# A change to a kernel

A Trainium2 kernel in raw Bass. Each change is traced through the code before it is run; then its result is given, and at the end why.

## The inputs

The reference program's inputs, by name, type and shape:

~~~text
L0_attn_a_x: float32 [2, 1024, 128]
L0_attn_a_Wq_w: float32 [128, 128]
L0_attn_a_Wq_b: float32 [128]
L0_attn_a_Wk_w: float32 [128, 128]
L0_attn_a_Wk_b: float32 [128]
L0_attn_a_Wv_w: float32 [128, 128]
L0_attn_a_Wv_b: float32 [128]
L0_attn_a_Wo_w: float32 [128, 128]
L0_attn_a_Wo_b: float32 [128]
L0_attn_b_norm_weight: float32 [128]
L0_attn_b_w_q: float32 [128, 128]
L0_attn_b_w_k: float32 [128, 128]
L0_attn_b_w_v: float32 [128, 128]
L0_attn_b_w_f: float32 [128, 128]
L0_attn_b_gnorm_weight: float32 [128]
L0_attn_b_w_o: float32 [128, 128]
L0_ffn_Wqkv: float32 [6, 128, 3072]
L0_ffn_q_scale: float32 [6, 64]
L0_ffn_k_scale: float32 [6, 64]
L0_ffn_Wo: float32 [6, 1024, 128]
L0_ffn_ln_g: float32 [6, 128]
L0_ffn_ln_b: float32 [6, 128]
L0_ffn_W1: float32 [6, 128, 682]
L0_ffn_b1: float32 [6, 682]
L0_ffn_W2: float32 [6, 341, 128]
L0_ffn_b2: float32 [6, 128]
~~~

## The kernel

This version passes the check below. Parts that the changes do not touch are left out, as marked.

~~~python
from contextlib import ExitStack
import concourse.bass as bass
from concourse import mybir
F32 = mybir.dt.float32
BF16 = mybir.dt.bfloat16
F32R = mybir.dt.float32r
ALU = mybir.AluOpType
ACT = mybir.ActivationFunctionType
AX = mybir.AxisListType
P = 128
B, T, D = 2, 1024, 128
N = B * T
CH = 512
# ... lines 14 to 17 left out
DEPTH, HEADS, DH, WIN = 6, 16, 64, 32
INNER = HEADS * DH
PAIRS = HEADS // 2
BLK = 64
NB = CH // BLK
KEYS = BLK + WIN
QK_SCALE = 8.0
FI = int(D * 4 * 2 / 3)
FT = -(-FI // P)
# ... lines 27 to 32 left out
NL = len(LV)
NE = NL - 1
CM = NE + 2
TU = 2
# ... lines 37 to 39 left out
SS_SCALE = 2.0 ** 16
SS_EPS = 1e-24 * SS_SCALE
SS_BACK = 8 * 0.6931471805599453
ONE = 1
def pipelined(eng, per, count, lag, slot, peel_last=False):
    def run(it, first=False, end=False):
        for j in range(lag if end else per):
            def unit(k, j=j):
                back, jj = divmod(j - k, per)
                if (first and back < 0) or (end and back >= 0):
                    return None
                return it + back, jj
# ... lines 52 to 59 left out
def hybrid_kernel(nc, w, c, out):
    ctx = ExitStack()
    scope = [ctx]
    def sb(name, shape, dt=F32):
        return scope[0].enter_context(nc.sbuf_tensor(name, shape, dt))
    def sem(name):
        return ctx.enter_context(nc.semaphore(name))
# ... lines 67 to 73 stand in the diff
        ident = sb("ident", [P, P])
        identb = sb("identb", [P, P], BF16)
        jmean = sb("jmean", [P, P])
        cen = sb("cen", [P, NC, CH])
        sqr = sb("sqr", [P, NC, CH])
        rstd = sb("rstd", [P, NC, CH])
        const_ld = sem("const_ld")
# ... lines 81 to 83 left out
        def cs(k):
            return slice(k * CH, (k + 1) * CH)
# ... lines 86 to 94 left out
        def ln_act(act, n, after=None):
# ... lines 96 to 123 left out
        ln_eps = sb("ln_eps", [P, 1])
        ss_eps = sb("ss_eps", [P, 1])
        ss_back = sb("ss_back", [P, 1])
# ... lines 127 to 139 left out
        def x_copies(act):
            for k in range(NC):
                act.wait_ge(tin_mm, k + 1)
                act.activation(xT[:, cs(k)], bank[k][:, :], ACT.Copy).then_inc(tin_cp, 1)
            act.wait_ge(eps_set, 3)
        def eps_values(dve):
            dve.memset(ln_eps[:, :], LN_EPS).then_inc(eps_set, 1)
            dve.memset(ss_eps[:, :], SS_EPS).then_inc(eps_set, 1)
            dve.memset(ss_back[:, :], SS_BACK).then_inc(eps_set, 1)
        def x_ready(pe, k):
            pe.wait_ge(tin_cp, k + 1)
# ... lines 151 to 157 stand in the diff
        stack(1, 3, *common)
        out_mm, out_cp, out_st = sem("out_mm"), sem("out_cp"), sem("out_st")
        with ExitStack() as inner:
            scope[0] = inner
            otok = sb("otok", [P, N // P, D])
            with nc.Block() as block:
                @block.tensor
# ... lines 165 to 184 left out
def stage_a(nc, w, c, sem, bank, wide, xT, y, ident, identb, ln_pe, ln_act, ln_dve, cs, ln_call, cen, sqr, rstd,
# ... lines 186 to 196 left out
    def step_at(x):
        m, i = divmod(x, STEPS)
        c_, j = (0, i) if i < 4 else (1, i - 4)
        q0 = max(P * j, CH * c_)
        return m, c_, j, q0, CH * (c_ + 1)
    def is_diag(x):
        _, c_, j, _, _ = step_at(x)
# ... lines 204 to 233 left out
    with ExitStack() as st:
# ... lines 235 to 238 left out
        bias = sb("a_bias", [P, 4])
# ... lines 240 to 252 left out
        oT = sb("a_oT", [P, T])
# ... lines 254 to 265 left out
        st_mm, exp_done, mask_done, pv_mm, oz_cp = (sem("a_st_mm"), sem("a_exp_done"), sem("a_mask_done"),
                                                    sem("a_pv_mm"), sem("a_oz_cp"))
# ... lines 268 to 281 left out
        with nc.Block() as block:
# ... lines 283 to 345 left out
                def values(x):
                    m, c_, j, q0, q1 = step_at(x)
                    b, qd = divmod(m, 4)
                    if j == 0:
                        pe.wait_ge(oz_cp, 2 * m + c_)
                    if is_diag(x):
                        pe.wait_ge(mask_done, diags_before(x) + 1)
                    else:
                        pe.wait_ge(exp_done, 4 * x + 4)
                    for e in range(4):
                        t = pe.matmul(bank[3][32 * e:32 * e + 32, q0 - CH * c_:CH], vz[:, QB * b + j, 4 * qd + e, :],
                                      pT[:, x % 3, e, 0:q1 - q0], start=(j == 0), stop=(q1 - q0 == P),
                                      skip_group_check=True)
                    t.then_inc(pv_mm, 1)
# ... lines 360 to 484 left out
            def _(dve):
# ... lines 486 to 494 left out
                for g in range(GS):
                    for t in turns(g):
# ... lines 497 to 519 left out
                        elif kind == "out":
# ... lines 521 to 526 left out
                            dve.tensor_tensor(dst.rearrange("p t (e r) -> p t e r", r=HD), r[:, :, :, 0:HD],
                                              rs[:, i, :, :].rearrange("p t (e a) -> p t e a", a=1).broadcast_to([P, 4, 4, HD]),
                                              ALU.mult).then_inc(wide_done, 1)
                        elif kind == "heads":
                            if n:
                                dve.wait_ge(wide_mm, place["proj", n - 1, 0] + 1)
                            dve.tensor_scalar(oT[:, :], o[:, :], bias[:, 2:3], None, ALU.add).then_inc(wide_done, 1)
                        else:
                            xs = xT[:, n * T:(n + 1) * T]
                            dve.scalar_tensor_tensor(out=xs, in0=o[:, :], scalar=bias[:, 3:4], in1=xs,
                                                     op0=ALU.add, op1=ALU.add).then_inc(wide_done, 1)
# ... lines 538 to 548 stand in the diff
            return st.enter_context(nc.sbuf_tensor(f"b{rep}_{name}", shape, dt))
        PAD = BLK
        xs = sb("xs", [P, N])
        rot = sb("rot", [P, 4, T])
        band = sb("band", [P, 2, 4 * KEYS], BF16)
        head_of = sb("head_of", [P, 32])
        take = sb("take", [P, 4, P], F32R)
        minus_hi = sb("minus_hi", [P, 1])
        wqkv = sb("wqkv", [P, 3, PAIRS, P])
        wo = sb("wo", [P, PAIRS, P])
        qks = sb("qks", [P, 2, DEPTH])
        lng = sb("lng", [P, 2])
        w1 = sb("w1", [P, 2, FT * P])
        w2 = sb("w2", [P, FT, P])
        b1 = sb("b1", [P, 2, FT])
        b2 = sb("b2", [P, 1])
        sq = sb("sq", [P, 4, CH])
        rn = sb("rn", [P, CH])
        rhi = sb("rhi", [P, CH], F32R)
        rsp = sb("rsp", [P, CH], F32R)
        roll = sb("roll", [P, 12 * CH + PAD + T])
        prc = roll[:, 0:8 * CH].rearrange("p (r i c) -> p r i c", r=4, i=2)
        prs = roll[:, 8 * CH:12 * CH].rearrange("p (r i c) -> p r i c", r=2, i=2)
        kr = roll[:, 12 * CH:12 * CH + PAD + T]
        sws = sb("sws", [P, 2, 2, CH])
        va = sb("va", [P, 2, 2, 1 + 2 * CH // P, P])
        vs = sb("vs", [P, 2, 2, 2 * CH // P, P])
        prob = sb("prob", [P, 4, NB, P])
        nmx = sb("nmx", [P, 2, NB])
# ... lines 578 to 580 left out
        oT = sb("oT", [P, 2, CH])
        hid = sb("hid", [P, FT, CH])
        fin, gel = cen[:, 0, :], cen[:, 1:1 + FT, :]
        fsq, frs = sqr[:, 2, :], sqr[:, 3, :]
        L0 = DEPTH * rep
        FIRST = 2
        PER = 2 * 2 * PAIRS
        HALF = PER // 2
        FLAG = HALF + 3
        FSTEPS = 6
        LAG = 5
        ZERO = 8
        def two_runs(first, second):
            return bass.AP(roll[:, :].tensor, first, [roll[:, :].ap[0], [second - first, 2], [1, CH]])
        def um(u):
            return PER * (L0 + u[0]) + u[1], u[1] % 4
        def twos(u):
            return PER // 2 * (L0 + u[0]) + u[1] // 2
        def fours(u):
            return PER // 4 * (L0 + u[0]) + u[1] // 4
        def group(u):
            return u[1] // 4 % 2, u[1] % 4 // 2, u[1] % 2
        def pair(u):
            return u[1] % HALF // 2
        def chunk(u):
            return 2 * (u[1] // HALF) + u[1] % 2
        def ending(u):
            return isinstance(u[0], int) and u[0] == DEPTH - 1 and u[1] >= HALF
        def ffn(u):
            if u is None or ending(u) or u[1] % HALF >= 2 * FSTEPS:
                return None, None, None
            which, step = divmod(u[1] % HALF, FSTEPS)
            k = 2 * (u[1] // HALF) + which
            return step, k, NC * (L0 + u[0]) + k
        def ffn_out(u):
            if u is None or ending(u) or u[1] % HALF not in (FSTEPS, 2 * FSTEPS):
                return None, None
            k = 2 * (u[1] // HALF) + u[1] % HALF // FSTEPS - 1
            return k, NC * (L0 + u[0]) + k
        UALL, CEND = PER * (L0 + DEPTH), NC * (L0 + DEPTH - 1) + 2
# ... lines 621 to 628 stand in the diff
            lo = k * CH + (k * CH % T == 0)
            return ((xs[0:BLK, cs(k)], y[0:BLK, cs(k)]),
                    (xs[BLK:P, lo:(k + 1) * CH], y[BLK:P, lo - 1:(k + 1) * CH - 1]))
        with nc.Block() as block:
            @block.sync
            def _(sp):
# ... lines 635 to 654 left out
                def slot(j, unit, sp=sp):
                    a, b, e = unit(0), unit(1), unit(5)
                    if e and closes(e) and not ending(e):
                        C = NC * (L0 + e[0]) + chunk(e)
# ... lines 659 to 662 left out
                    if b:
                        U, r = um(b)
# ... lines 665 to 675 left out
                    if e:
                        U, r = um(e)
# ... lines 678 to 700 left out
                    if a:
                        U, r = um(a)
# ... lines 703 to 710 left out
                    ok, OC = ffn_out(g)
# ... lines 712 to 718 left out
            def _(pool):
                if rep == 0:
                    for s in S.values():
                        pool.sem_inc(s, ONE)
                for t in (w1[:, :, :], w2[:, :, :], b1[:, :, :], kr[:, 0:PAD], va[:, :, :, 0, :], prob[:, :, :, 0:P - KEYS]):
                    pool.memset(t, 0.0).then_inc(S["zeroed"], 1)
                pool.wait_ge(S["zeroed"], ONE + ZERO * rep + 6)
                for b in range(B):
# ... lines 727 to 743 stand in the diff
                        pool.wait_ge(S["f_gelu"], ONE + C + 1)
                        pool.tensor_tensor(hid[:, :, :], hid[:, :, :], gel, ALU.mult).then_inc(S["f_hid"], 1)
                pipelined(pool, PER, DEPTH, LAG, slot)
            @block.tensor
            def _(pe):
                ln_pe(pe, ln_call, lambda k: xT[:, cs(k)])
                pe.wait_ge(S["const_ld"], ONE + 80 * (rep + 1))
                pe.wait_ge(S["take_set"], ONE + rep + 1)
                def key_bank_free(u, pe=pe):
                    step, k, C = ffn(u)
                    if step == 0:
                        pe.wait_ge(S["f_cen"], ONE + C + 1)
                    elif step == 1:
# ... lines 757 to 782 stand in the diff
                    for o, e in ((0, 0), (1, 1), (1, 0), (0, 1)):
                        es = slice(e * DH, (e + 1) * DH)
                        pe.matmul(wide[0][o * BLK:(o + 1) * BLK, e * CH:e * CH + 4 * KEYS], identb[es, es],
                                  band[es, 1 if o or kb % 2 else 0, :], start=True, stop=False, skip_group_check=True)
                def values(d, h, pe=pe):
                    UD, kd = um(d)
# ... lines 789 to 795 stand in the diff
                            n = 2 * (2 * h + m) + o
# ... lines 797 to 826 stand in the diff
                        W = wqkv[:, :, pair(a), :]
                        X = xs[:, cs(k)]
                        if isinstance(a[0], int) and a[0] == 0:
                            pe.wait_ge(S["wqkv_ld"], ONE + 16 * (PAIRS * L0 + (FIRST if j < 2 * FIRST else PAIRS)))
                        elif j < HALF and r == 0:
                            pe.wait_ge(S["wqkv_ld"], ONE + 16 * (PAIRS * (L0 + a[0]) + pair(a) + 2))
                        if j % HALF < 2:
                            pe.wait_ge(S["xin_done"], ONE + 16 * (8 * (L0 + a[0]) + 2 * (k + 1)))
# ... lines 835 to 862 stand in the diff
                        p0 = pair(a) - r // 2
                        for t in range(2):
                            at = (2 * (j // HALF) + r // 2) * CH + (2 * (r % 2) + t) * P
# ... lines 866 to 920 stand in the diff
                pe.wait_ge(S["pt_cp"], ONE + 2 * UALL)
                pe.wait_ge(S["o_cp"], ONE + UALL)
                pe.wait_ge(S["y_done"], ONE + CEND)
                pe.wait_ge(S["y_add"], ONE + UALL)
                for n in range(2):
                    pe.wait_ge(S["f_in"], ONE + CEND + n + 1)
                    for i in range(FT):
                        if n == 0 and i == 2:
                            pe.wait_ge(S["f_cen"], ONE + CEND + 1)
# ... lines 930 to 940 left out
                pe.wait_ge(S["f_gcp"], ONE + FT * CEND + FT)
                pe.wait_ge(S["f_acp"], ONE + FT * CEND + FT)
                for n in range(2):
                    pe.wait_ge(S["f_hid"], ONE + CEND + n + 1)
                    for i in range(FT):
                        m = pe.matmul(bank[end_out[n]], w2[:, i, :], end_hid[n][:, i, :], start=(i == 0), stop=(i == FT - 1))
                    m.then_inc(S["f_out"], 1)
            @block.scalar
            def _(act):
# ... lines 950 to 1030 stand in the diff
                    act.wait_ge(S["va_mm"], ONE + UALL)
                    for to, frm in shifted(2 + n):
                        act.activation(to, frm, ACT.Copy).then_inc(S["fin_done"], 16)
                def last_square(n, act=act):
                    act.wait_ge(S["f_cen"], ONE + CEND + n + 1)
                    act.activation(end_fsq[n], end_fin[n], ACT.Square).then_inc(S["f_sq"], 1)
                def last_rstd(n, act=act):
                    act.wait_ge(S["f_var"], ONE + CEND + n + 1)
                    act.activation(end_frs[n], bank[end_var[n]], ACT.Ln, bias=ln_eps[:, 0:1]).then_inc(S["f_lnv"], 1)
# ... lines 1040 to 1067 left out
            def _(dve):
# ... lines 1069 to 1075 left out
                dve.tensor_copy(take[:, :, :], prs[:, 0, 0, :].rearrange("p (s f) -> p s f", s=4)).then_inc(S["take_set"], 1)
                dve.wait_ge(norm_done, NC * (ln_call + 1))
                dve.wait_ge(S["take_set"], ONE + rep + 1)
                dve.wait_ge(S["ld"], ONE + 64 * (rep + 1))
                def products(U, r, a, i, done, dve=dve):
                    t = slice((r % 2) * CH, (r % 2 + 1) * CH)
                    scale = qks[:, i, a[0]:a[0] + 1] if isinstance(a[0], int) else qks[:, i, bass.ds(a[0], 1)]
                    both = bank[i][:, :].rearrange("p (a c) -> p a c", a=1).broadcast_to([P, 2, CH])
# ... lines 1084 to 1147 stand in the diff
                        dve.wait_ge(S["y_done"], ONE + CEND - 1 + k)
                    else:
                        dve.wait_ge(S["y_add"], ONE + UALL - 3 + k)
                    dve.tensor_tensor(xT[:, cs(k)], xT[:, cs(k)], y[:, cs(k)], ALU.add).then_inc(S["x_done"], 1)
                def last_cen(n, dve=dve):
                    dve.wait_ge(S["f_mean"], ONE + CEND + n + 1)
                    dve.tensor_tensor(end_fin[n], xs[:, cs(2 + n)], bank[end_mean[n]], ALU.subtract).then_inc(S["f_cen"], 1)
# ... lines 1155 to 1160 left out
                    dve.tensor_scalar(end_hid[n][:, i, :], bank[end_a[n][i]], b1[:, 0, i:i + 1], None, ALU.add).then_inc(S["f_acp"], 1)
# ... lines 1162 to 1164 left out
                    dve.tensor_tensor(end_hid[n], end_hid[n], end_gel[n], ALU.mult).then_inc(S["f_hid"], 1)
# ... lines 1166 to 1188 left out
def stage_c(nc, w, c, sem, ps, bank, xT, y, ident, jmean, ln_eps, cen, sqr, rstd, ln_pe, ln_act, ln_dve, norm_done, cs, ln_call):
    with ExitStack() as st:
        def sb(name, shape, dt=F32):
            return st.enter_context(nc.sbuf_tensor("c_" + name, shape, dt))
# ... lines 1193 to 1208 left out
        oT = sb("oT", [P, N])
# ... lines 1210 to 1213 left out
        W = sb("W", [P, 2, NL, TU, D])
# ... lines 1215 to 1390 left out
        pt_mm, pt_cp, zi_mm, zi_cp, wi_exp = sem("c_pt_mm"), sem("c_pt_cp"), sem("c_zi_mm"), sem("c_zi_cp"), sem("c_wi_exp")
# ... lines 1392 to 1400 left out
        def chunk(u, t, i):
            g = (TU * u + t) * 2 + i
            return g // CB, g % CB
# ... lines 1404 to 1429 left out
                def turn(u, l, at):
                    for t in range(TU):
                        m = pe.transpose(by_half(ps[:, at:at + UW], t), W[:, u % 2, l, t, :], ident[:, :])
                    return m
# ... lines 1434 to 1515 left out
                def values(u):
                    pe.wait_ge(bl_done, u + 1)
                    for t in range(TU):
                        for i in range(2):
                            b, g = chunk(u, t, i)
                            at = (i * TU + t) * CK
                            for h in range(HG):
                                m = pe.matmul(bank[5][head(h), at:at + CK], H[head(h), b, DG:2 * DG, g],
                                              pi[head(h), u % 2, at:at + CK], start=True, stop=True)
                    m.then_inc(oi_mm, 1)
                    pe.wait_ge(bt_done, u + 1)
                    pe.wait_ge(t2_cp, min(u + 3, UN))
                    pe.wait_ge(pt_cp, min(u + 2, UN))
                    for i in range(2):
                        for t in range(TU):
                            for h in range(HG):
                                m = pe.matmul(bank[6 + i][head(h), t * CK:(t + 1) * CK], kv[half(i), TU * u + t, 1, head(h)],
                                              bT[half(i), h, t * CK:(t + 1) * CK], start=True, stop=True)
                    m.then_inc(oo_mm, 1)
# ... lines 1535 to 1614 left out
                def values(u):
                    act.wait_ge(oi_mm, u + 1)
                    if u >= 1:
                        act.wait_ge(o_add, u)
                    act.activation(oi[:, :], bank[5][:, 0:UW], ACT.Copy).then_inc(oi_cp, 1)
# ... lines 1620 to 1723 left out
                def values(u):
                    dve.wait_ge(oo_mm, u + 1)
                    dve.wait_ge(oi_cp, u + 1)
                    dve.tensor_tensor(oT[:, cols(u)].rearrange("p (t i x) -> p i t x", t=TU, i=2),
                                      ps[:, 6 * CH:8 * CH].rearrange("p (i c) -> p i c", i=2)[:, :, 0:P].rearrange("p i (t x) -> p i t x", t=TU),
                                      oi[:, :].rearrange("p (i t x) -> p i t x", t=TU, i=2), ALU.add).then_inc(o_add, 1)
# ... lines 1730 to 1836 left out
    scale = base[None, :].astype(np.float64) ** power[:, None]
    scale = np.concatenate([scale, scale], -1)
# ... lines 1839 to 1853 left out
    at, half = np.arange(P) % CK, np.arange(P) // CK
# ... lines 1855 to 1877 left out
    for group, named in ((w, inputs), (c, constants())):
# ... lines 1879 to 1886 left out
~~~

## The check

Each version is built for the chip and then run in the instruction-level simulator with its race detector on. The run must end, and the outputs must be finite and agree with the reference within bounds. A version can fail by a data race, a semaphore race, a deadlock, NaN or inf, wrong values, a read of memory that it has not written, or a refusal by the build. The simulator fills memory that was never written with NaN and refuses most reads of bytes that still belong to an earlier tile. The race detector takes semaphore waits and drains, with what follows from them, as order. Queue order serves between TensorE's matmuls and transposes, except in the row-tile case below; on another engine it does not order a compute instruction's write after an earlier compute instruction's read, whatever the distance. It also counts as data races, when nothing orders them, two engines on one PSUM bank and 32-partition quadrant, reads included; two matmuls from different row tiles of one tiling mode into one bank and quadrant; and two Pool instructions in which different Q7 cores both read or both write the same 16 partitions, the cores being counted from each operand's start partition. A wait on an engine's compute instruction covers its earlier compute instructions. Most reads of SBUF or PSUM bytes last written under another tensor's name are refused, padding included.

## Change 1, to the kernel above

~~~diff
--- before.py
+++ after.py
@@ -67,7 +67,6 @@
     with ctx:
         ps = ctx.enter_context(nc.psum_tensor("ps", [P, 8 * CH], F32))
         bank = [ps[:, k * CH:(k + 1) * CH] for k in range(8)]
-        norms = ps[:, :].rearrange("p (k c) -> p k c", c=CH)[:, 6:8, :]
         wide = [ps[:, 4 * CH:6 * CH], ps[:, 6 * CH:8 * CH]]
         xT = sb("xT", [P, N])
         y = sb("y", [P, N])
@@ -151,7 +150,7 @@
         stage_a(nc, w, c, sem, bank, wide, xT, y, ident, identb, ln_pe, ln_act, ln_dve, cs, 0, cen, sqr, rstd,
                 (x_loads, x_turns, x_copies, eps_values, x_ready), (cen_done, lnv_done, norm_done))
         S = stack_semaphores(sem)
-        common = (S, nc, w, c, bank, wide, xT, y, ident, identb, jmean, norms, ln_eps, ss_eps, ss_back,
+        common = (S, nc, w, c, bank, wide, xT, y, ident, identb, jmean, ln_eps, ss_eps, ss_back,
                   ln_pe, ln_act, ln_dve, norm_done, cs, cen, sqr)
         stack(0, 1, *common)
         stage_c(nc, w, c, sem, ps, bank, xT, y, ident, jmean, ln_eps, cen, sqr, rstd, ln_pe, ln_act, ln_dve, norm_done, cs, 2)
@@ -538,11 +537,11 @@
 def stack_semaphores(sem):
     names = """ld const_ld zeroed take_set wqkv_ld wo_ld ffw_ld q_mm k_mm ss_mm nb_mm va_mm vs_ld
             s_mm t_mm pv_mm wo_mm sqq_done sqk_done ln_done hi_done rn_done split_done va_cp exp_done
-            pt_cp o_cp pq_done pk_done swap_ld add_done kn_done smax_done
+            pt_cp o_cp pq_done pk_done swap_ld add_done s_go qn_done kn_done smax_done
             ssum_done rinv_done pn_done y_add xin_done fin_done
             f_mean f_cen f_sq f_var f_lnv f_rstd f_norm f_in f_g f_gcp f_a f_acp f_gelu f_hid f_out y_done x_done"""
     return {n: sem("b_" + n) for n in names.split()}
-def stack(rep, ln_call, S, nc, w, c, bank, wide, xT, y, ident, identb, jmean, norms, ln_eps, ss_eps, ss_back,
+def stack(rep, ln_call, S, nc, w, c, bank, wide, xT, y, ident, identb, jmean, ln_eps, ss_eps, ss_back,
           ln_pe, ln_act, ln_dve, norm_done, cs, cen, sqr):
     with ExitStack() as st:
         def sb(name, shape, dt=F32):
@@ -621,8 +620,8 @@
         more = prc[:, :, :, :].rearrange("p a b c -> p (a b) c")
         end_fin, end_fsq, end_frs = (fin, sqr[:, 0, :]), (fsq, sqr[:, 1, :]), (frs, sq[:, 0, :])
         end_gel, end_hid = (gel, sq[:, 1:1 + FT, :]), (hid[:, :, :], more[:, 0:FT, :])
-        end_mean, end_var, end_out = (0, 1), (7, 4), (0, 7)
-        end_g, end_a = ((5, 6, 0), (1, 5, 6)), ((2, 3, 7), (4, 2, 3))
+        end_mean, end_var, end_out = (0, 1), (2, 4), (0, 2)
+        end_g, end_a = ((5, 6, 0), (1, 5, 6)), ((7, 3, 2), (4, 7, 3))
         def closes(u):
             return pair(u) == PAIRS - 1
         def shifted(k):
@@ -727,17 +726,17 @@
                     pool.memset(xs[BLK:P, b * T:b * T + 1], 0.0).then_inc(S["zeroed"], 1)
                 def slot(j, unit, pool=pool):
                     v, u = unit(1), unit(3)
+                    if v:
+                        U, r = um(v)
+                        pool.wait_ge(S["swap_ld"], ONE + 64 * (U + 1))
+                        pool.tensor_tensor(prc[:, r, :, :], prc[:, r, :, :], sws[:, r % 2, :, :], ALU.add)\
+                            .then_inc(S["add_done"], 1)
                     if u:
                         U, r = um(u)
                         pool.wait_ge(S["rinv_done"], ONE + U + 1)
                         pool.tensor_tensor(prob[:, r, :, P - KEYS:P], prob[:, r, :, P - KEYS:P],
                                            rinv[:, r % 2, :].rearrange("p (b a) -> p b a", a=1).broadcast_to([P, NB, KEYS]),
                                            ALU.mult).then_inc(S["pn_done"], 1)
-                    if v:
-                        U, r = um(v)
-                        pool.wait_ge(S["swap_ld"], ONE + 64 * (U + 1))
-                        pool.tensor_tensor(prc[:, r, :, :], prc[:, r, :, :], sws[:, r % 2, :, :], ALU.add)\
-                            .then_inc(S["add_done"], 1)
                     step, k, C = ffn(unit(FLAG))
                     if step == 5:
                         pool.wait_ge(S["f_acp"], ONE + FT * C + FT)
@@ -757,26 +756,17 @@
                         pe.wait_ge(S["f_lnv"], ONE + C + 1)
                     elif step in (2, 3, 4):
                         pe.wait_ge(S["f_gcp"], ONE + FT * C + step - 1)
-                def value_bank_free(u, pe=pe):
+                def hidden_bank_free(u, pe=pe):
                     step, k, C = ffn(u)
                     ok, OC = ffn_out(u)
                     if step in (2, 3, 4):
                         pe.wait_ge(S["f_acp"], ONE + FT * C + step - 1)
                     if ok is not None:
                         pe.wait_ge(S["y_done"], ONE + OC + 1)
-                def scores_ready(UC, pe=pe):
-                    pe.wait_ge(S["exp_done"], ONE + UC)
-                    pe.wait_ge(S["kn_done"], ONE + UC + 1)
-                def turn(UD, kd, h, c_=None, pe=pe):
-                    if c_:
-                        pe.wait_ge(S["kn_done"], ONE + um(c_)[0] + 1)
-                    if h == 0:
-                        pe.wait_ge(S["pn_done"], ONE + UD + 1)
+                def turn(UD, kd, h, pe=pe):
                     pe.wait_ge(S["pt_cp"], ONE + 2 * UD + h)
                     for i in range(4):
                         e, m = divmod(i, 2)
-                        if i == 3 and c_:
-                            pe.wait_ge(S["exp_done"], ONE + um(c_)[0])
                         t = pe.transpose(bank[6][:, i * P:(i + 1) * P], prob[:, kd, 4 * e + 2 * h + m, :], ident[:, :])
                     t.then_inc(S["t_mm"], 1)
                 def mask(kb, pe=pe):
@@ -789,7 +779,7 @@
                     g, pr, c2 = group(d)
                     pe.wait_ge(S["pt_cp"], ONE + 2 * UD + h + 1)
                     if h == 0:
-                        pe.wait_ge(S["o_cp"], ONE + UD)
+                        pe.wait_ge(S["y_add"], ONE + UD)
                         pe.wait_ge(S["vs_ld"], ONE + 64 * fours(d) + 32 * (kd % 2 + 1))
                     for m in range(2):
                         for o in range(2):
@@ -797,30 +787,45 @@
                             v = va[:, g, pr, 1 + 4 * c2 + n // 2, :] if o else vs[:, g, pr, 4 * c2 + n // 2, :]
                             for e in range(2):
                                 es = slice(e * DH, (e + 1) * DH)
-                                t = pe.matmul(bank[2][es, n * BLK:(n + 1) * BLK], v[:, es],
+                                t = pe.matmul(bank[7][es, n * BLK:(n + 1) * BLK], v[:, es],
                                               pT[:, h, 2 * e + m, o * BLK:(o + 1) * BLK],
                                               start=(n == 0), stop=(n == NB - 1), skip_group_check=True)
                     t.then_inc(S["pv_mm"], 1)
                 def strips(U, d, pe=pe):
                     pe.wait_ge(S["sqk_done"], ONE + U + 1)
                     if d:
-                        pe.wait_ge(S["y_add"], ONE + um(d)[0])
+                        pe.wait_ge(S["pt_cp"], ONE + 2 * um(d)[0] + 2)
                     for s in range(4):
-                        m = pe.matmul(bank[3][32 * s:32 * s + 32, :], head_of[:, :], sq[:, s, :],
+                        m = pe.matmul(bank[6][32 * s:32 * s + 32, :], head_of[:, :], sq[:, s, :],
                                       start=True, stop=True, skip_group_check=True)
                     m.then_inc(S["ss_mm"], 1)
-                def spreads(b, d, pe=pe):
-                    UB, kb = um(b)
-                    pe.wait_ge(S["split_done"], ONE + twos(b) + 1)
-                    pe.wait_ge(S["kn_done"], ONE + UB)
-                    pe.matmul(bank[7], take[:, 2 * (kb % 2) + 1, :], rsp[:, :], start=True, stop=True)
-                    if d:
-                        pe.wait_ge(S["pt_cp"], ONE + 2 * um(d)[0] + 2)
-                    pe.matmul(bank[6], take[:, 2 * (kb % 2), :], rsp[:, :], start=True, stop=True).then_inc(S["nb_mm"], 1)
                 def slot(j, unit, pe=pe):
-                    a, b, c_, d, f, f0 = unit(0), unit(2), unit(3), unit(4), unit(FLAG), unit(FLAG + 1)
+                    a, p, b, d, e, f, f0 = unit(0), unit(1), unit(2), unit(4), unit(5), unit(FLAG), unit(FLAG + 1)
                     step, fk, C = ffn(f)
                     ok, OC = ffn_out(f)
+                    if d:
+                        UD, kd = um(d)
+                        pe.wait_ge(S["pn_done"], ONE + UD + 1)
+                        if p and j % 2 == 0:
+                            pe.wait_ge(S["ln_done"], ONE + twos(p) + 1)
+                        turn(UD, kd, 0)
+                    if e:
+                        UE, ke = um(e)
+                        if isinstance(e[0], int) and e[0] == 0:
+                            pe.wait_ge(S["wo_ld"], ONE + 16 * PAIRS * (L0 + 1))
+                        elif e[1] < HALF and e[1] % 2 == 0:
+                            pe.wait_ge(S["wo_ld"], ONE + 16 * (PAIRS * (L0 + e[0]) + pair(e) + 1))
+                        pe.wait_ge(S["o_cp"], ONE + UE + 1)
+                        pe.matmul(bank[7], wo[:, pair(e), :], oT[:, ke % 2, :], start=True, stop=True).then_inc(S["wo_mm"], 1)
+                    if b:
+                        UB, kb = um(b)
+                        pe.wait_ge(S["split_done"], ONE + twos(b) + 1)
+                        if p:
+                            pe.wait_ge(S["pk_done"], ONE + um(p)[0] + 1)
+                        pe.matmul(bank[1][:, :], take[:, 2 * (kb % 2), :], rsp[:, :], start=True, stop=True)
+                        key_bank_free(f0)
+                        pe.matmul(bank[2][:, :], take[:, 2 * (kb % 2) + 1, :], rsp[:, :], start=True, stop=True)\
+                            .then_inc(S["nb_mm"], 1)
                     if a:
                         U, r = um(a)
                         k = chunk(a)
@@ -835,28 +840,52 @@
                         pe.wait_ge(S["va_cp"], ONE + U)
                         pe.matmul(bank[0][:, :], W[:, 0, :], X, start=True, stop=True).then_inc(S["q_mm"], 1)
                     if d:
-                        UD, kd = um(d)
-                        turn(UD, kd, 0, c_)
-                    if c_:
-                        UC, kc = um(c_)
-                        if not d:
-                            scores_ready(UC)
-                        mask(kc)
+                        turn(UD, kd, 1)
+                    hidden_bank_free(f0)
+                    if step in (2, 3, 4):
+                        i = step - 2
+                        pe.wait_ge(S["f_in"], ONE + C + 1)
+                        if fk == 0:
+                            pe.wait_ge(S["ffw_ld"], ONE + 208 * (L0 + f[0] + 1))
+                        pe.matmul(bank[3][:, :], w1[:, 0, i * P:(i + 1) * P], fin, start=True, stop=True).then_inc(S["f_a"], 1)
+                    if ok is not None:
+                        pe.wait_ge(S["f_hid"], ONE + OC + 1)
+                        for i in range(FT):
+                            m = pe.matmul(bank[3][:, :], w2[:, i, :], hid[:, i, :], start=(i == 0), stop=(i == FT - 1))
+                        m.then_inc(S["f_out"], 1)
+                    if a:
+                        if b:
+                            pe.wait_ge(S["qn_done"], ONE + UB + 1)
+                        pe.matmul(bank[1][:, :], W[:, 1, :], X, start=True, stop=True).then_inc(S["k_mm"], 1)
+                    if b:
+                        pe.wait_ge(S["exp_done"], ONE + UB)
+                        pe.wait_ge(S["kn_done"], ONE + UB + 1)
+                        pe.sem_inc(S["s_go"], 1)
+                        mask(kb)
                         for m in range(4):
-                            for o, e in ((0, 0), (1, 1), (1, 0), (0, 1)):
+                            for o, e2 in ((0, 0), (1, 1), (1, 0), (0, 1)):
                                 n = 2 * m + o
-                                at = PAD + (kc % 2) * CH + n * BLK - WIN
-                                es = slice(e * DH, (e + 1) * DH)
-                                g = pe.matmul(wide[0][o * BLK:(o + 1) * BLK, e * CH + m * KEYS:e * CH + (m + 1) * KEYS],
-                                              prc[es, kc, 0, n * BLK:(n + 1) * BLK], kr[es, at:at + KEYS],
+                                at = PAD + (kb % 2) * CH + n * BLK - WIN
+                                es = slice(e2 * DH, (e2 + 1) * DH)
+                                g = pe.matmul(wide[0][o * BLK:(o + 1) * BLK, e2 * CH + m * KEYS:e2 * CH + (m + 1) * KEYS],
+                                              prc[es, kb, 0, n * BLK:(n + 1) * BLK], kr[es, at:at + KEYS],
                                               start=False, stop=(m == 3), skip_group_check=True)
                         g.then_inc(S["s_mm"], 1)
-                    key_bank_free(f0)
-                    if a:
-                        pe.wait_ge(S["pk_done"], ONE + U)
-                        pe.matmul(bank[1][:, :], W[:, 1, :], X, start=True, stop=True).then_inc(S["k_mm"], 1)
+                    if a and j % 2:
+                        strips(U, d)
                     if d:
-                        turn(UD, kd, 1)
+                        values(d, 0)
+                        values(d, 1)
+                    if step in (0, 1, 2, 3, 4) and b:
+                        pe.wait_ge(S["kn_done"], ONE + UB + 1)
+                    if step == 0:
+                        pe.wait_ge(S["fin_done"], ONE + 32 * (C + 1))
+                        pe.matmul(bank[2][:, :], jmean[:, :], xs[:, cs(fk)], start=True, stop=True).then_inc(S["f_mean"], 1)
+                    elif step == 1:
+                        pe.wait_ge(S["f_sq"], ONE + C + 1)
+                        pe.matmul(bank[2][:, :], jmean[:, :], fsq, start=True, stop=True).then_inc(S["f_var"], 1)
+                    elif step in (2, 3, 4):
+                        pe.matmul(bank[2][:, :], w1[:, 1, i * P:(i + 1) * P], fin, start=True, stop=True).then_inc(S["f_g"], 1)
                     if a:
                         pe.wait_ge(S["sqq_done"], ONE + U + 1)
                         pe.wait_ge(S["pq_done"], ONE + U + 1)
@@ -866,55 +895,18 @@
                             m = pe.matmul(bank[0][:, 2 * t * P:2 * (t + 1) * P], xs[:, at:at + P], wqkv[:, 2, p0:p0 + 2, :].rearrange("p a f -> p (a f)"),
                                           start=(t == 0), stop=(t == 1), skip_group_check=True)
                         m.then_inc(S["va_mm"], 1)
-                    if a and j % 2:
-                        strips(U, d)
-                    value_bank_free(f0)
-                    if d:
-                        values(d, 0)
-                        values(d, 1)
-                    if b:
-                        spreads(b, d)
-                    if d:
-                        if isinstance(d[0], int) and d[0] == 0:
-                            pe.wait_ge(S["wo_ld"], ONE + 16 * PAIRS * (L0 + 1))
-                        elif d[1] < HALF and d[1] % 2 == 0:
-                            pe.wait_ge(S["wo_ld"], ONE + 16 * (PAIRS * (L0 + d[0]) + pair(d) + 1))
-                        pe.wait_ge(S["o_cp"], ONE + UD + 1)
-                        pe.wait_ge(S["y_add"], ONE + UD)
-                        if a and j % 2:
-                            pe.wait_ge(S["ln_done"], ONE + twos(a) + 1)
-                        pe.matmul(bank[3][:, :], wo[:, pair(d), :], oT[:, kd % 2, :], start=True, stop=True).then_inc(S["wo_mm"], 1)
-                    if step in (2, 3, 4):
-                        i = step - 2
-                        pe.wait_ge(S["f_in"], ONE + C + 1)
-                        if fk == 0:
-                            pe.wait_ge(S["ffw_ld"], ONE + 208 * (L0 + f[0] + 1))
-                        pe.matmul(bank[2], w1[:, 0, i * P:(i + 1) * P], fin, start=True, stop=True).then_inc(S["f_a"], 1)
-                    if ok is not None:
-                        pe.wait_ge(S["f_hid"], ONE + OC + 1)
-                        for i in range(FT):
-                            m = pe.matmul(bank[2], w2[:, i, :], hid[:, i, :], start=(i == 0), stop=(i == FT - 1))
-                        m.then_inc(S["f_out"], 1)
-                    if step in (0, 1, 2, 3, 4) and a:
-                        pe.wait_ge(S["pk_done"], ONE + U + 1)
-                    if step == 0:
-                        pe.wait_ge(S["fin_done"], ONE + 32 * (C + 1))
-                        pe.matmul(bank[1][:, :], jmean[:, :], xs[:, cs(fk)], start=True, stop=True).then_inc(S["f_mean"], 1)
-                    elif step == 1:
-                        pe.wait_ge(S["f_sq"], ONE + C + 1)
-                        pe.matmul(bank[1][:, :], jmean[:, :], fsq, start=True, stop=True).then_inc(S["f_var"], 1)
-                    elif step in (2, 3, 4):
-                        pe.matmul(bank[1][:, :], w1[:, 1, i * P:(i + 1) * P], fin, start=True, stop=True).then_inc(S["f_g"], 1)
                 pipelined(pe, PER, DEPTH, LAG, slot)
                 pe.wait_ge(S["va_cp"], ONE + UALL)
+                pe.wait_ge(S["qn_done"], ONE + UALL)
+                pe.wait_ge(S["kn_done"], ONE + UALL)
                 for n in range(2):
                     if n == 1:
                         pe.wait_ge(S["pk_done"], ONE + UALL)
                         pe.wait_ge(S["f_gcp"], ONE + FT * CEND)
                     pe.wait_ge(S["fin_done"], ONE + 32 * (CEND + n + 1))
                     pe.matmul(bank[end_mean[n]], jmean[:, :], xs[:, cs(2 + n)], start=True, stop=True).then_inc(S["f_mean"], 1)
-                pe.wait_ge(S["kn_done"], ONE + UALL)
                 pe.wait_ge(S["exp_done"], ONE + UALL)
+                pe.wait_ge(S["f_gcp"], ONE + FT * CEND)
                 for n in range(2):
                     pe.wait_ge(S["f_sq"], ONE + CEND + n + 1)
                     pe.matmul(bank[end_var[n]], jmean[:, :], end_fsq[n], start=True, stop=True).then_inc(S["f_var"], 1)
@@ -950,81 +942,76 @@
                 ln_act(act, ln_call)
                 act.preload_act_table_set("natural_log_exp_and_others")
                 def slot(j, unit, act=act):
-                    a, c_, d, f, f0 = unit(0), unit(3), unit(4), unit(FLAG), unit(FLAG + 1)
+                    a, p, c_, d, e, f, f0 = unit(0), unit(1), unit(3), unit(4), unit(5), unit(FLAG), unit(FLAG + 1)
                     step, fk, C = ffn(f)
                     before, fk0, C0 = ffn(f0)
                     def turned(h):
                         act.wait_ge(S["t_mm"], ONE + 2 * UD + h + 1)
                         act.activation(pT[:, h, :, :], bank[6].rearrange("p (i q) -> p i q", i=4), ACT.Copy)\
                             .then_inc(S["pt_cp"], 1)
-                    def query_squares():
-                        act.wait_ge(S["pq_done" if before == 5 else "q_mm"], ONE + U + 1)
-                        act.activation(sq[:, 2 * (r % 2), :], bank[0][:, :], ACT.Square).then_inc(S["sqq_done"], 1)
                     def inverse_norms(n):
                         act.wait_ge(S["ss_mm"], ONE + n + 1)
                         act.wait_ge(S["split_done"], ONE + n)
-                        act.activation(rn[:, :], bank[3][:, :], ACT.Ln, bias=ss_eps[:, 0:1], scale=SS_SCALE)\
+                        act.activation(rn[:, :], bank[6], ACT.Ln, bias=ss_eps[:, 0:1], scale=SS_SCALE)\
                             .then_inc(S["ln_done"], 1)
                         act.wait_ge(S["ln_done"], ONE + n + 1)
                         act.activation(rhi[:, :], rn[:, :], ACT.Exp, bias=ss_back[:, 0:1], scale=-0.5).then_inc(S["hi_done"], 1)
                         act.wait_ge(S["hi_done"], ONE + n + 1)
                         act.activation(rn[:, :], rn[:, :], ACT.Exp, bias=ss_back[:, 0:1], scale=-0.5).then_inc(S["rn_done"], 1)
-                    if a:
-                        U, r = um(a)
-                    if d:
-                        UD, kd = um(d)
+                    if e:
+                        UE, ke = um(e)
+                        act.wait_ge(S["pv_mm"], ONE + 2 * UE + 2)
+                        act.activation(oT[:, ke % 2, :], bank[7], ACT.Copy).then_inc(S["o_cp"], 1)
+                    if step == 1:
+                        act.wait_ge(S["f_cen"], ONE + C + 1)
+                        act.activation(fsq, fin, ACT.Square).then_inc(S["f_sq"], 1)
                     if before == 1:
                         act.wait_ge(S["f_var"], ONE + C0 + 1)
-                        act.activation(frs, bank[1][:, :], ACT.Ln, bias=ln_eps[:, 0:1]).then_inc(S["f_lnv"], 1)
+                        act.activation(frs, bank[2][:, :], ACT.Ln, bias=ln_eps[:, 0:1]).then_inc(S["f_lnv"], 1)
+                        act.wait_ge(S["f_lnv"], ONE + C0 + 1)
+                        act.activation(frs, frs, ACT.Exp, scale=-0.5).then_inc(S["f_rstd"], 1)
                     elif before in (2, 3, 4):
                         i = before - 2
                         act.wait_ge(S["f_g"], ONE + FT * C0 + i + 1)
-                        act.activation(gel[:, i, :], bank[1][:, :], ACT.Identity, bias=b1[:, 1, i:i + 1]).then_inc(S["f_gcp"], 1)
-                    if a and before != 5:
-                        query_squares()
+                        act.activation(gel[:, i, :], bank[2][:, :], ACT.Identity, bias=b1[:, 1, i:i + 1]).then_inc(S["f_gcp"], 1)
+                    if p:
+                        UP, rp = um(p)
+                        act.wait_ge(S["va_mm"], ONE + UP + 1)
+                        at = 1 + 4 * (rp // 2) + 2 * (rp % 2)
+                        act.activation(va[:, group(p)[0], :, at:at + 2, :].rearrange("p e t d -> p t e d"),
+                                       bank[0][:, :].rearrange("p (t e d) -> p t e d", t=2, e=2), ACT.Copy)\
+                            .then_inc(S["va_cp"], 1)
                     if d:
+                        UD, kd = um(d)
                         turned(0)
-                    if a and before == 5:
-                        query_squares()
-                    if before == 1:
-                        act.wait_ge(S["f_lnv"], ONE + C0 + 1)
-                        act.activation(frs, frs, ACT.Exp, scale=-0.5).then_inc(S["f_rstd"], 1)
-                    if step == 1:
-                        act.wait_ge(S["f_cen"], ONE + C + 1)
-                        act.activation(fsq, fin, ACT.Square).then_inc(S["f_sq"], 1)
-                    if a:
-                        act.wait_ge(S["k_mm"], ONE + U + 1)
-                        act.activation(sq[:, 2 * (r % 2) + 1, :], bank[1][:, :], ACT.Square).then_inc(S["sqk_done"], 1)
-                    if d:
-                        turned(1)
+                    if step == 2:
+                        act.wait_ge(S["f_norm"], ONE + C + 1)
+                        act.activation(fin, fin, ACT.Identity, bias=lng[:, 1:2]).then_inc(S["f_in"], 1)
                     if before == 5:
                         act.preload_act_table_set("natural_log_exp_and_others")
                     if c_:
                         UC, kc = um(c_)
                         act.wait_ge(S["smax_done"], ONE + UC + 1)
                         for i in range(NB):
-                            e, m = divmod(i, 4)
-                            g = act.activation(prob[:, kc, i, P - KEYS:P], wide[0][:, e * CH + m * KEYS:e * CH + (m + 1) * KEYS],
+                            h, m = divmod(i, 4)
+                            g = act.activation(prob[:, kc, i, P - KEYS:P], wide[0][:, h * CH + m * KEYS:h * CH + (m + 1) * KEYS],
                                                ACT.Exp, bias=nmx[:, kc % 2, i:i + 1])
                         g.then_inc(S["exp_done"], 1)
                     if a:
-                        act.wait_ge(S["va_mm"], ONE + U + 1)
-                        at = 1 + 4 * (r // 2) + 2 * (r % 2)
-                        act.activation(va[:, group(a)[0], :, at:at + 2, :].rearrange("p e t d -> p t e d"),
-                                       bank[0][:, :].rearrange("p (t e d) -> p t e d", t=2, e=2), ACT.Copy)\
-                            .then_inc(S["va_cp"], 1)
-                    if step == 2:
-                        act.wait_ge(S["f_norm"], ONE + C + 1)
-                        act.activation(fin, fin, ACT.Identity, bias=lng[:, 1:2]).then_inc(S["f_in"], 1)
+                        U, r = um(a)
+                        act.wait_ge(S["q_mm"], ONE + U + 1)
+                        act.activation(sq[:, 2 * (r % 2), :], bank[0][:, :], ACT.Square).then_inc(S["sqq_done"], 1)
                     if d:
-                        act.wait_ge(S["pv_mm"], ONE + 2 * UD + 2)
-                        act.activation(oT[:, kd % 2, :], bank[2], ACT.Copy).then_inc(S["o_cp"], 1)
-                    if a and j % 2:
-                        inverse_norms(twos(a))
+                        turned(1)
                     if step == 5:
                         act.preload_act_table_set("gelu_and_others")
                         act.wait_ge(S["f_gcp"], ONE + FT * C + FT)
                         act.activation(gel, gel, ACT.Gelu).then_inc(S["f_gelu"], 1)
+                    if a:
+                        act.wait_ge(S["k_mm"], ONE + U + 1)
+                        act.activation(sq[:, 2 * (r % 2) + 1, :], bank[1][:, :], ACT.Square).then_inc(S["sqk_done"], 1)
+                        if j % 2:
+                            inverse_norms(twos(a))
                 pipelined(act, PER, DEPTH, LAG, slot)
                 def last_shift(n, act=act):
                     act.wait_ge(S["y_add"], ONE + UALL - 1 + n)
@@ -1084,64 +1071,65 @@
                     dve.scalar_tensor_tensor(out=two_runs((2 * r + i) * CH, (8 + 2 * (r % 2) + i) * CH), in0=both, scalar=scale,
                                              in1=rot[:, 2 * i:2 * i + 2, t], op0=ALU.mult, op1=ALU.mult).then_inc(S[done], 1)
                 def slot(j, unit, dve=dve):
-                    a, b, c_, d, f, f0 = unit(0), unit(2), unit(3), unit(5), unit(FLAG), unit(FLAG + 1)
+                    p, b, c_, e, f, f0 = unit(1), unit(2), unit(3), unit(5), unit(FLAG), unit(FLAG + 1)
                     step, fk, C = ffn(f)
                     before, fk0, C0 = ffn(f0)
                     ok, OC = ffn_out(f0)
-                    if d:
-                        UD, kd = um(d)
-                        ys = y[:, cs(chunk(d))]
-                        dve.wait_ge(S["wo_mm"], ONE + UD + 1)
-                        dve.tensor_tensor(ys, bank[3][:, :], ys, ALU.add).then_inc(S["y_add"], 1)
-                    if before == 0:
-                        dve.wait_ge(S["f_mean"], ONE + C0 + 1)
-                        dve.tensor_tensor(fin, xs[:, cs(fk0)], bank[1][:, :], ALU.subtract).then_inc(S["f_cen"], 1)
-                    if before in (2, 3, 4):
-                        i = before - 2
-                        dve.wait_ge(S["f_a"], ONE + FT * C0 + i + 1)
-                        dve.tensor_scalar(hid[:, i, :], bank[2], b1[:, 0, i:i + 1], None, ALU.add).then_inc(S["f_acp"], 1)
-                    if ok is not None:
-                        dve.wait_ge(S["f_out"], ONE + OC + 1)
-                        dve.scalar_tensor_tensor(out=y[:, cs(ok)], in0=bank[2], scalar=b2[:, 0:1], in1=y[:, cs(ok)],
-                                                 op0=ALU.add, op1=ALU.add).then_inc(S["y_done"], 1)
-                    if a:
-                        U, r = um(a)
-                        if b:
-                            dve.wait_ge(S["swap_ld"], ONE + 64 * (U - 1))
-                        dve.wait_ge(S["q_mm" if before == 5 else "sqq_done"], ONE + U + 1)
-                        products(U, r, a, 0, "pq_done")
+                    if p:
+                        UP, rp = um(p)
+                        if c_:
+                            dve.wait_ge(S["swap_ld"], ONE + 64 * (UP - 1))
+                        dve.wait_ge(S["sqq_done"], ONE + UP + 1)
+                        products(UP, rp, p, 0, "pq_done")
+                        dve.wait_ge(S["sqk_done"], ONE + UP + 1)
+                        products(UP, rp, p, 1, "pk_done")
+                    if c_:
+                        UC, kc = um(c_)
+                        sc = wide[0][:, :].rearrange("p (h c) -> p h c", h=2)[:, :, 0:4 * KEYS]\
+                            .rearrange("p h (i k) -> p h i k", k=KEYS)
+                        dve.wait_ge(S["s_mm"], ONE + UC + 1)
+                        dve.tensor_reduce(nmx[:, kc % 2, :], sc, AX.X, ALU.max, negate=True).then_inc(S["smax_done"], 1)
                     if step == 2:
                         dve.wait_ge(S["f_rstd"], ONE + C + 1)
                         if fk == 0:
                             dve.wait_ge(S["ffw_ld"], ONE + 208 * (L0 + f[0] + 1))
                         dve.scalar_tensor_tensor(out=fin, in0=fin, scalar=lng[:, 0:1], in1=frs,
                                                  op0=ALU.mult, op1=ALU.mult).then_inc(S["f_norm"], 1)
-                    if c_:
-                        UC, kc = um(c_)
-                        sc = wide[0][:, :].rearrange("p (h c) -> p h c", h=2)[:, :, 0:4 * KEYS]\
-                            .rearrange("p h (i k) -> p h i k", k=KEYS)
-                        dve.wait_ge(S["s_mm"], ONE + UC + 1)
-                        dve.tensor_reduce(nmx[:, kc % 2, :], sc, AX.X, ALU.max, negate=True).then_inc(S["smax_done"], 1)
+                    if before == 0:
+                        dve.wait_ge(S["f_mean"], ONE + C0 + 1)
+                        dve.tensor_tensor(fin, xs[:, cs(fk0)], bank[2][:, :], ALU.subtract).then_inc(S["f_cen"], 1)
+                    if before in (2, 3, 4):
+                        i = before - 2
+                        dve.wait_ge(S["f_a"], ONE + FT * C0 + i + 1)
+                        dve.tensor_scalar(hid[:, i, :], bank[3][:, :], b1[:, 0, i:i + 1], None, ALU.add).then_inc(S["f_acp"], 1)
+                    if ok is not None:
+                        dve.wait_ge(S["f_out"], ONE + OC + 1)
+                        dve.scalar_tensor_tensor(out=y[:, cs(ok)], in0=bank[3][:, :], scalar=b2[:, 0:1], in1=y[:, cs(ok)],
+                                                 op0=ALU.add, op1=ALU.add).then_inc(S["y_done"], 1)
                     if b and j % 2 == 0:
                         n = twos(b)
                         dve.wait_ge(S["rn_done"], ONE + n + 1)
                         dve.scalar_tensor_tensor(out=rsp[:, :], in0=rhi[:, :].bitcast(F32), scalar=minus_hi[:, 0:1], in1=rn[:, :],
                                                  op0=ALU.mult, op1=ALU.add).then_inc(S["split_done"], 1)
-                    if a:
-                        dve.wait_ge(S["sqk_done"], ONE + U + 1)
-                        products(U, r, a, 1, "pk_done")
+                    if b:
+                        UB, kb = um(b)
+                        dve.wait_ge(S["add_done"], ONE + UB + 1)
+                        dve.wait_ge(S["nb_mm"], ONE + UB + 1)
+                        dve.tensor_tensor(prc[:, kb, 0, :], prc[:, kb, 0, :], bank[1][:, :], ALU.mult).then_inc(S["qn_done"], 1)
+                    if e:
+                        UE, ke = um(e)
+                        ys = y[:, cs(chunk(e))]
+                        dve.wait_ge(S["wo_mm"], ONE + UE + 1)
+                        dve.tensor_tensor(ys, bank[7], ys, ALU.add).then_inc(S["y_add"], 1)
+                    if b:
+                        at = PAD + (kb % 2) * CH
+                        dve.tensor_tensor(kr[:, at:at + CH], prc[:, kb, 1, :], bank[2][:, :], ALU.mult).then_inc(S["kn_done"], 1)
                     if c_:
                         dve.wait_ge(S["exp_done"], ONE + UC + 1)
                         dve.tensor_reduce(ssm[:, kc % 2, :], prob[:, kc, :, P - KEYS:P], AX.X, ALU.add)\
                             .then_inc(S["ssum_done"], 1)
                         dve.wait_ge(S["ssum_done"], ONE + UC + 1)
                         dve.reciprocal(rinv[:, kc % 2, :], ssm[:, kc % 2, :]).then_inc(S["rinv_done"], 1)
-                    if b:
-                        UB, kb = um(b)
-                        dve.wait_ge(S["add_done"], ONE + UB + 1)
-                        dve.wait_ge(S["nb_mm"], ONE + UB + 1)
-                        at = 12 * CH + PAD + (kb % 2) * CH
-                        dve.tensor_tensor(two_runs(2 * kb * CH, at), prc[:, kb, :, :], norms, ALU.mult).then_inc(S["kn_done"], 1)
                 pipelined(dve, PER, DEPTH, LAG, slot)
                 def add_x(k, dve=dve):
                     if k < 2:
~~~

### Trace

1. The diff, hunk by hunk:
 - The alias `norms` (banks 6 and 7) goes, also from `common` and `stack`.
 - Semaphores `s_go` and `qn_done` are added.
 - The closing feed-forward banks are renumbered: `end_var` (2, 4), `end_out` (0, 2), `end_a` ((7, 3, 2), (4, 7, 3)).
 - Pool does the add of `unit(1)` before the probability scaling of `unit(3)`.
 - PE helpers: `turn` loses its waits, `scores_ready` and `spreads` go, `values` moves to bank 7 and waits `y_add`, and `strips` moves to bank 6 and waits `pt_cp`.
 - PE slot: reordered. Spreads go to banks 1 and 2, the k projection stays in bank 1, feed-forward uses banks 2 and 3, and wo uses bank 7 for `e = unit(5)`.
 - PE tail: new waits on `qn_done`, `kn_done` and `f_gcp`.
 - ACT slot: reordered. The value copy is for `p = unit(1)` and the `oT` copy for `e`.
 - DVE slot: products for `p`. The multiply is split into `qn_done` (bank 1) and `kn_done` (bank 2).

2. `s_go` gets ONE from Pool and `pe.sem_inc(S["s_go"], 1)` per unit. No printed line waits on it, so it guards nothing and no printed wait can be met by either increment. `qn_done` is incremented by DVE once per unit, and its waits are ONE + UB + 1 and ONE + UALL, which agree.

3. Pool order. Could Pool and DVE block each other? In slot j Pool's add of p needs `swap_ld` of p, which needs DVE's products of p, the first work in DVE slot j. The scaling of c_ needs `rinv_done`, at the end of DVE slot j. DVE's `qn` of b needs `add_done` of b, made in Pool slot j-1. No cycle here.

4. Bank 6. `strips` in odd slot j writes it after `pt_cp` reaches 2*UD + 2. ACT reads it in Ln. `turn(UD, kd, 0)` in slot j+1 waits `ln_done` at twos(p) + 1, with p the odd unit just handled. When d is absent, at j = 1 and 3, the strips of slot 3 wait `sqk_done` of unit 3. ACT issued that after the Ln of slot 1, and a wait on an engine's compute instruction covers its earlier compute ones. Closed.

5. Bank 7. `values(d)` waits `y_add` ONE + UD, so unit UD-1's bank has been added. In the next slot ACT copies it after `pv_mm`, wo waits `o_cp` ONE + UE + 1, and DVE adds after `wo_mm`. For d = unit 0 nothing was there before within the pipeline. The chain is complete.

6. Bank 0. `va` of U, at the end of PE slot j, waits `pq_done` ONE + U + 1, which DVE now makes in slot j+1. Does this deadlock? DVE slot j needs `nb_mm`, `wo_mm`, `s_mm` of c_ and `f_out` of f0, all issued before that `va`. DVE slot j+1 starts with products(p = U), needing `sqq_done` from ACT slot j and an older swap. It proceeds. The next q projection, of unit U + 1, waits `va_cp` ONE + U + 1. Bank 0 is ordered.

7. Bank 2 and the feed-forward. Step 0 waits `kn_done` of b, then writes the mean. DVE reads it next slot (`f_cen`), and `key_bank_free(f0)` waits `f_cen` before the spread. The variance uses `f_lnv`, the gates `f_gcp`. In the drain, f at j = 0 has index 13, which gives no step, so the missing b does no harm. Bank 3 has `f_acp` and `y_done` through `hidden_bank_free`. Ordered in the printed lines.

8. Bank 1, middle trip, a = unit 10, p = 9, b = 8. The k of 9 is in bank 1. The spread of 8 waits `pk_done` ONE + 10, so DVE has read k of 9, and `sqk_done` was met before that. The k projection of 10 waits `qn_done` ONE + 9, and DVE's qn of 8 follows products(9) in its slot. Ordered.

9. Bank 1, first trips. The removed line was `pe.wait_ge(S["pk_done"], ONE + U)` before every k projection. What replaces it? Its replacement `pk_done` wait is nested: `if b:` ... `if p: pe.wait_ge(S["pk_done"], ONE + um(p)[0] + 1)`. The other is `if b: pe.wait_ge(S["qn_done"], ONE + UB + 1)`. With `first`, `unit(2)` at j = 1 gives back = -1 and returns None. So at slot 1, U = 1, p = 0, b = None, and neither wait is emitted.

10. Could another wait before that projection imply `pk_done` of unit 0 (value ONE + 1)? On PE:
 - Slot 0, before `va`: `sqq_done` ONE + 1 and `pq_done` ONE + 1. DVE issues `products(..., 0, "pq_done")` first, then waits `sqk_done` and issues `products(..., 1, "pk_done")`. The first says nothing of the later second.
 - Slot 1: `wqkv_ld` for the first two pairs and `xin_done` for chunk 1. The first is a load count; the second counts DVE's `shift` copies, issued before unit 0's products. The SP preamble is left out, and the first loads have no printed tie to unit 0's products.
 - Slot 1: `va_cp` ONE + 1. ACT's copy of unit 0 follows `va_mm` and ACT's squares of unit 0. This covers ACT's read of bank 1 (`sqk_done`), not DVE's.
 - `hidden_bank_free(f0)`: f0 is None, no wait. d is None, so no turn or values. `strips` comes after the projection.
 Nothing reaches `pk_done`.

11. The pair of accesses: DVE `products(0, 0, p, 1, "pk_done")` reads `both` from `bank[1]`, all 128 partitions. PE `pe.matmul(bank[1][:, :], W[:, 1, :], X, start=True, stop=True)` for unit 1 writes the same bank in all four quadrants. The Trainium skill's PSUM page says the hardware neither arbitrates nor stalls two engines in one bank and quadrant, and that such accesses must be guarded by a semaphore. Queue order on PE does not bind DVE. The actual times may keep them apart, PE having `va` and q to run and ACT a copy, but there is no order.

12. Remaining places, briefly. `prc` slot reuse: products of p overwrite unit p-4 after `s_mm` of p-3 was waited on DVE, and PE's scores had waited `kn_done`. `rsp` is rewritten after `nb_mm` of the odd unit. `sq` is rewritten after `ss_mm` in `inverse_norms`. Step 5 falls on even j, since FLAG is 19 and the index is 5 or 11 modulo 16, so Ln never runs under the gelu set. These close.

13. Weighing. No cycle was found, and the arithmetic maps `take` and the banks consistently (q in bank 1, k in bank 2). The one open place is the first fill of the pipeline, slot 1 of each stack call, where the k projection of unit 1 is not ordered after DVE's read of k of unit 0. It is present on every schedule as missing order, so a data race on PSUM bank 1 is the forecast.

Verdict before the run: it fails with a data race (chance of passing: 7 in 100).

### Result

The version failed with a data race.

~~~text
PsumBankConflict: PSUM bank conflict (core 0): PE WRITE(ps) and the earlier DVE READ(ps) both use PSUM bank 1, partitions 0-31, and nothing orders them: the earlier instruction is DVE instruction #330 and engine PE is only synchronized with DVE instructions through #329.
Prior Instruction I-14369 : DVE TensorScalarPtr wait:S[b_sqk_done]>=2 out=[dt.float32@b0_roll_set+512:[[7232, 128], [4096, 2], [1, 512]]] in=[dt.float32@ps_set+512:[[4096, 128], [0, 2], [1, 512]], dt.float32@b0_qks_set+6:[[12, 128], [1, 1]], dt.float32@b0_rot_set+2048:[[4096, 128], [1024, 2], [1, 512]]] op0=AluOpType.mult reverse0=False op1=AluOpType.mult reverse1=False apply_transpose=False is_tensor_scalar_addr=False is_scalar_tensor_tensor=True is_tensor_tensor_scan=False negate_second_output=False  update:S[b_pk_done]++1
Current Instruction I-6773 :  PE Matmult out=[dt.float32@ps_set+512:[[4096, 128], [1, 512]]] in=[dt.float32@b0_xs_set+512:[[2048, 128], [1, 512]], dt.float32@b0_wqkv_set+1024:[[3072, 128], [1, 128]]] start_tensor_calc=True stop_tensor_calc=True tile_size=(128, 128) tile_position=(0, 0)  update:S[b_k_mm]++1
~~~

## Trying a fix

Steps 9 to 11 found it: I-14369, DVE #330, waits `b_sqk_done` >= 2, reads bank 1 (`ps_set+512`) and updates `b_pk_done`; I-6773 is unit 1's `k_mm` write. PE reaches only #329. Where `b` is absent, the projection needs `pk_done` at ONE + U.

~~~diff
--- before.py
+++ after.py
@@ -857,4 +857,6 @@
                         if b:
                             pe.wait_ge(S["qn_done"], ONE + UB + 1)
+                        else:
+                            pe.wait_ge(S["pk_done"], ONE + U)
                         pe.matmul(bank[1][:, :], W[:, 1, :], X, start=True, stop=True).then_inc(S["k_mm"], 1)
                     if b:
~~~

In slot 1 the wait is for ONE + 1, which DVE's products of unit 0 supply from earlier ACT work, so no cycle forms. In slot 0 the count already stands, in the second stack too. From slot 2 `qn_done` serves; in the drain the scores' `kn_done` wait orders successive bank 1 spreads. The left-out SP lines could still hide a race or deadlock, but the printed chains close. Chance of passing: 82 in 100.

The patched version passed the check.

The run confirms that the wait on `pk_done` at ONE + U, where `b` is absent, closes the race; the patched version was not run on a chip. It cures the fault. In slot 0 the count is already there, so only slot 1 gains order: PE gives up the overlap of unit 1's k projection with DVE's read. The reordering stays whole. The printed lines show no second place to mend.

## Why change 1 failed

The rule, from the check and the Trainium skill's PSUM page, is that two engines on one bank and quadrant need an order. Before the change, `pe.wait_ge(S["pk_done"], ONE + U)`, under no condition but `if a:`, gave it before each k projection, those of the first slots included. That page says the chip does not stall and colliding reads mostly return wrong data. Nothing in the failing version prevents such overlap; whether a chip's timing produces it was not tried.

The trace in hindsight. The forecast was right, and by the true cause. Step 9 decided it, step 10 closed the other ways to `pk_done`, and step 11 named the pair in the message.

Step 1 has two small errors. "`turn` loses its waits": it loses those on `kn_done`, `pn_done` and `exp_done` but keeps `pt_cp`. "new waits on `qn_done`, `kn_done` and `f_gcp`": the tail's `kn_done` wait at ONE + UALL stood there before and only moved up. Neither touched the finding. Step 7's drain reason is thin: at j = 0 b is still present, and where it is missing, from j = 2 on, f has index 15, 16 or 17. Index 15 gives no step, and `ending` is what excludes 16 and 17, so the conclusion stands.

Step 10 left the SP preamble open as unprinted; the message settles that no load wait ties PE to that DVE read. The patched version, which differs from the failing one only in the added branch, bears out under the check the closings on order in steps 3 to 8 and 12.

To carry over. When a change replaces a wait before a PSUM access by waits nested under other pipeline stages, run the peeled first and last slots by hand. Check that each earlier access of another engine to that bank and quadrant, read or write, is still ordered first where those stages are None, by a wait there or through an earlier one.
